# A change to a kernel

A Trainium2 kernel in Tile for eight cores. Each change is traced through the code before it is run; then its result is given, and at the end why.

## The inputs

From the reference program:

~~~python
kernel_name = 'mk_macaron_d1_jaxref_r2_a7ff87'
~~~

The reference program's inputs, by name, type and shape, before any split over the cores:

~~~text
L0_attn_x: bfloat16 [1, 4096, 1024]
L0_attn_W_in: bfloat16 [2048, 1024]
L0_attn_conv_w: bfloat16 [1024, 4]
L0_attn_conv_b: bfloat16 [1024]
L0_attn_W_xproj: bfloat16 [96, 1024]
L0_attn_W_dt: bfloat16 [1024, 64]
L0_attn_b_dt: bfloat16 [1024]
L0_attn_A_log: bfloat16 [1024, 16]
L0_attn_Dskip: bfloat16 [1024]
L0_attn_W_out: bfloat16 [1024, 1024]
L0_ffn_weight: bfloat16 [1024, 1024]
L0_ffn_bias: bfloat16 [1024]
~~~

## The kernel

This version passes the check below.

~~~python
from contextlib import ExitStack
import concourse.bass as bass
import concourse.tile as tile
from concourse import mybir
from concourse.masks import make_identity
F32 = mybir.dt.float32
BF16 = mybir.dt.bfloat16
F16 = mybir.dt.float16
ALU = mybir.AluOpType
AF = mybir.ActivationFunctionType
AX = mybir.AxisListType
P = 128
D = 1024
KB = D // P
NST = 16
NCH = 4
CT = 1024
GROUP = [list(range(8))]
LN_EPS = 1e-5
W_EPS = 1e-10
def input_shard_spec():
    ch = ("core_a", "core_b", "hbm")
    return {
        "L0_attn_W_in": (None, ch),
        "L0_attn_W_out": (None, ch),
        "L0_ffn_weight": (None, ch),
        "L0_attn_conv_w": (ch, None),
        "L0_attn_conv_b": (ch,),
        "L0_attn_W_xproj": (None, ch),
        "L0_attn_W_dt": (ch, None),
        "L0_attn_b_dt": (ch,),
        "L0_attn_A_log": (ch, None),
        "L0_attn_Dskip": (ch,),
    }
def kernel(tc, ins, outs):
    nc = tc.nc
    ins = {k: v[tuple(slice(None) for _ in v.shape)] for k, v in ins.items()}
    outs = [o[tuple(slice(None) for _ in o.shape)] for o in outs]
    pid = nc.sync.partition_id()
    x_d = ins["L0_attn_x"].rearrange("a t d -> (a t) d")
    out_d = outs[0].rearrange("a t d -> (a t) d")
    bc_d = [nc.dram_tensor(f"bc_scratch{c}", [96, CT], F16) for c in range(NCH)]
    with ExitStack() as es:
        const = es.enter_context(tc.tile_pool(name="const", bufs=1))
        work = es.enter_context(tc.tile_pool(name="work", bufs=2))
        stage = es.enter_context(tc.tile_pool(name="stage", bufs=4))
        scanp = es.enter_context(tc.tile_pool(name="scanp", bufs=3))
        bcp = es.enter_context(tc.tile_pool(name="bcp", bufs=2))
        psw = es.enter_context(tc.tile_pool(name="psw", bufs=2, space=bass.MemoryType.PSUM))
        psy = es.enter_context(tc.tile_pool(name="psy", bufs=1, space=bass.MemoryType.PSUM))
        es.enter_context(tc.manual_schedule())
        def bank(tag, shape=(P, 512), dtp=F32):
            return psw.tile(list(shape), dtp, name="ps_" + tag, tag=tag)
        open_now = [0]
        def collective(shared_outs, body, shared_ins=(), sems=1, stream=None, gap=1):
            while open_now[0]:
                yield
            open_now[0] = 1
            with tc.collective(
                replica_groups=GROUP, shared_outs=shared_outs, shared_ins=list(shared_ins), sems=sems, stream=stream
            ) as cc:
                for _ in range(gap):
                    yield
                body(cc)
            open_now[0] = 0
            yield
        def a2a(out, in_, out_sync=None):
            def body(cc):
                inc = cc.remote_dma_broadcast_einops(
                    out, in_, remote_sem=cc.sems[0], rearrange="R P S F -> S P R F"
                )
                cc.wait_inc(cc.sems[0], inc, acquire=[out])
            return collective([out], body)
        def allgather(out, in_, stream=None):
            def body(cc):
                inc = cc.remote_dma_broadcast_einops(
                    out, in_, remote_sem=cc.sems[0], repeat="R P F -> S P R F"
                )
                cc.wait_inc(cc.sems[0], inc, acquire=[out])
            return collective([out], body, stream=stream)
        def drain(*gens):
            for g in gens:
                for _ in g:
                    pass
        wfn = bcp.tile([P, KB, P], BF16, name="wfn", tag="cc")
        nc.sync.dma_start(wfn[:], ins["L0_ffn_weight"].rearrange("(b p) i -> p b i", p=P))
        xt = [stage.tile([P, D], BF16, name="xt") for _ in range(NCH)]
        nc.sync.dma_start(xt[0][:], x_d[bass.ds(pid * P, P), :])
        winn = bcp.tile([P, 2 * KB, P], BF16, name="winn", tag="bb")
        w_in = ins["L0_attn_W_in"].rearrange("(b p) i -> p b i", p=P)
        nc.sync.dma_start(winn[:, 0:KB, :], w_in[:, 0:KB, :])
        nc.sync.dma_start(winn[:, KB:, :], w_in[:, KB:, :])
        won = bcp.tile([P, KB, P], BF16, name="won", tag="cc")
        nc.sync.dma_start(won[:], ins["L0_attn_W_out"].rearrange("(b p) i -> p b i", p=P))
        for c in range(1, NCH):
            nc.sync.dma_start(xt[c][:], x_d[bass.ds(pid * P + c * CT, P), :])
        ident = const.tile([P, P], BF16, name="ident")
        make_identity(nc, ident[:])
        ones = const.tile([P, P], F32, name="ones")
        nc.vector.memset(ones[:], 1.0)
        mhalf = const.tile([P, 1], F32, name="mhalf")
        nc.vector.memset(mhalf[:], -0.5)
        ident16 = const.tile([P, P], F16, name="ident16")
        nc.vector.tensor_copy(ident16[:], ident[:])
        acc = const.tile([P, 1], F32, name="acc")
        nc.vector.tensor_reduce(acc[:], wfn[:], axis=AX.XY, op=ALU.add, apply_absolute_value=True)
        accs = const.tile([P, 8, 1], F32, name="accs")
        drain(allgather(accs[:], acc[:]))
        def norm(halves, scale_ap, name, dtp, tag):
            st = work.tile([P, 2, 6], F32, name="st")
            for h in range(2):
                nc.vector.bn_stats(st[:, h, :], halves[h])
            mv = work.tile([P, 2], F32, name="mv")
            nc.vector.bn_aggr(mv[:], st[:])
            rs = work.tile([P, 1], F32, name="rs")
            nc.vector.tensor_scalar(rs[:], mv[:, 1:2], LN_EPS, None, ALU.add)
            nc.gpsimd.tensor_tensor(rs[:], rs[:], mhalf[:], ALU.pow)
            yield
            if scale_ap is not None:
                nc.vector.tensor_scalar(rs[:], rs[:], scale_ap, None, ALU.mult)
            xn = work.tile([P, D], dtp, name="xn", bufs=1)
            for h in range(2):
                nc.vector.tensor_scalar(
                    xn[:, h * 512 : h * 512 + 512], halves[h], mv[:, 0:1], rs[:], ALU.subtract, ALU.mult
                )
            yield
            pt = bank(tag, (P, KB, P), dtp)
            idt = ident if dtp == BF16 else ident16
            for j in range(KB):
                nc.tensor.transpose(pt[:, j, :], xn[:, j * P : j * P + P], idt[:])
            yield
            xnT = work.tile([P, KB, P], dtp, name=name)
            nc.scalar.copy(xnT[:], pt[:])
            return xnT
        wfT = const.tile([P, KB, D], BF16, name="wfT")
        winu = const.tile([P, KB, D], BF16, name="winu")
        winz = const.tile([P, KB, D], BF16, name="winz")
        woutT = const.tile([P, KB, D], BF16, name="woutT")
        def transpose_shard(src, tag):
            pt = bank("pb", (P, KB, P), BF16)
            for j in range(KB):
                nc.tensor.transpose(pt[:, j, :], src[:, j, :], ident[:])
            sh_t = work.tile([P, D], BF16, name="wsh", tag=tag, bufs=1)
            nc.scalar.copy(sh_t[:], pt[:].rearrange("p b i -> p (b i)"))
            return sh_t
        accp = bank("pc")
        nc.tensor.matmul(accp[:, :8], ones[:], accs[:, :, 0], start=True, stop=True)
        tot = const.tile([P, 1], F32, name="tot")
        nc.vector.tensor_reduce(tot[:], accp[:, :8], axis=AX.X, op=ALU.add)
        th = const.tile([P, 1], F32, name="th")
        nc.vector.tensor_scalar(th[:], tot[:], 1.0 / (D * D), W_EPS, ALU.mult, ALU.add)
        nth = const.tile([P, 1], F32, name="nth")
        nc.vector.tensor_scalar_mul(nth[:], th[:], -0.5)
        nc.vector.tensor_scalar_mul(th[:], th[:], 0.5)
        tern = work.tile([P, KB, P], BF16, name="tern", tag="xnT")
        tl = work.tile([P, KB, P], BF16, name="tl", tag="x1nT")
        nc.vector.tensor_scalar(tl[:], wfn[:], nth[:], None, ALU.is_lt)
        for h in range(2):
            sl = slice(h * 4, h * 4 + 4)
            nc.vector.scalar_tensor_tensor(tern[:, sl, :], wfn[:, sl, :], th[:, 0:1], tl[:, sl, :], ALU.is_gt, ALU.subtract)
        sh = const.tile([P, 1], F32, name="sh")
        nc.vector.tensor_scalar_mul(sh[:], tot[:], 0.5 / (D * D))
        wsh = transpose_shard(tern, "x2")
        drain(allgather(wfT[:], wsh[:], stream="w"))
        wsh = transpose_shard(winn[:, 0:KB, :], "o")
        drain(allgather(winu[:], wsh[:], stream="w"))
        def load_col(name, key, w=1):
            raw = const.tile([P, w], BF16, name=name + "_r")
            src = ins[key]
            if w == 1:
                src = src.unsqueeze(1)
            nc.scalar.dma_start(raw[:], src)
            f = const.tile([P, w], F32, name=name)
            return raw, f
        biasr = const.tile([P, D], BF16, name="biasr")
        nc.vector.memset(biasr[:], 0.0)
        nc.scalar.dma_start(biasr[0:1, :], ins["L0_ffn_bias"].unsqueeze(0))
        e0 = const.tile([P, P], BF16, name="e0")
        nc.vector.memset(e0[:], 0.0)
        nc.vector.memset(e0[0:1, :], 0.5)
        cols = {}
        for name, key, w in (
            ("cw", "L0_attn_conv_w", 4), ("cb", "L0_attn_conv_b", 1), ("bdt", "L0_attn_b_dt", 1),
            ("alog", "L0_attn_A_log", NST), ("dsk", "L0_attn_Dskip", 1),
        ):
            cols[name] = load_col(name, key, w)
        wxn = const.tile([96, P], BF16, name="wxn")
        nc.scalar.dma_start(wxn[:], ins["L0_attn_W_xproj"])
        wdn = const.tile([P, 64], BF16, name="wdn")
        nc.scalar.dma_start(wdn[:], ins["L0_attn_W_dt"])
        wxT = const.tile([P, 96], BF16, name="wxT")
        wdT = const.tile([96, P], BF16, name="wdT")
        amat = const.tile([P, NST], F32, name="amat")
        cdiag = const.tile([P, 4, P], BF16, name="cdiag")
        ddiag = const.tile([P, P], BF16, name="ddiag")
        cw, cb, bdt, alog, dsk = (cols[k][1] for k in ("cw", "cb", "bdt", "alog", "dsk"))
        def small_consts():
            for raw, f in cols.values():
                nc.vector.tensor_copy(f[:], raw[:])
            nc.scalar.activation(amat[:], alog[:], AF.Exp)
            nc.vector.tensor_scalar_mul(amat[:], amat[:], -1.0)
            for k in range(4):
                nc.vector.tensor_scalar_mul(cdiag[:, k, :], ident[:], cw[:, k : k + 1])
            nc.vector.tensor_scalar_mul(ddiag[:], ident[:], dsk[:, 0:1])
            pt = bank("pb", (P, P), BF16)
            nc.tensor.transpose(pt[:, :96], wxn[:], ident[:96, :96])
            nc.scalar.copy(wxT[:], pt[:, :96])
            pt2 = bank("pb", (P, P), BF16)
            nc.tensor.transpose(pt2[:64, :], wdn[:], ident[:])
            nc.vector.memset(wdT[:], 0.0)
            nc.scalar.copy(wdT[:64, :], pt2[:64, :])
        def halves_of(t):
            return [t[:, 0:512], t[:, 512:1024]]
        def ffn_half(src, xnT, h, tag):
            sl = slice(h * 512, h * 512 + 512)
            ps = bank(tag)
            nc.tensor.matmul(ps[:], e0[:], biasr[:, sl], start=True, stop=False)
            nc.tensor.matmul(ps[:], ident[:], src[:, sl], start=False, stop=False)
            for k in range(KB):
                nc.tensor.matmul(ps[:], xnT[:, k, :], wfT[:, k, sl], start=False, stop=(k == KB - 1))
            return ps
        x1nTs, ubufs, zTs, ucs, dts, dtus, yps = {}, {}, {}, {}, {}, {}, {}
        def proj_half(w, x1nT, h, tag):
            ps = bank(tag, (P, 4, P))
            for j in range(4):
                ob = h * 4 + j
                for k in range(KB):
                    nc.tensor.matmul(
                        ps[:, j, :], w[:, k, ob * P : ob * P + P], x1nT[:, k, :], start=(k == 0), stop=(k == KB - 1)
                    )
            return ps
        def stage_a(c):
            x1 = xt[c]
            xnT = yield from norm(halves_of(x1), sh[:, 0:1], "xnT", BF16, "pa")
            yield
            pss = [ffn_half(x1, xnT, 0, "pa")]
            yield
            pss.append(ffn_half(x1, xnT, 1, "pa"))
            nc.scalar.copy(x1[:, 0:512], pss[0][:])
            yield
            nc.scalar.copy(x1[:, 512:1024], pss[1][:])
            x1nT = yield from norm([p[:] for p in pss], None, "x1nT", F16, "pa")
            x1nTs[c] = x1nT
            yield
            uT = work.tile([P, KB, P], F16, name="uT", bufs=1)
            p0 = proj_half(winu, x1nT, 0, "pa")
            yield
            p1 = proj_half(winu, x1nT, 1, "pa")
            nc.scalar.copy(uT[:, 0:4, :], p0[:])
            yield
            nc.scalar.copy(uT[:, 4:8, :], p1[:])
            ub = work.tile([P, 16 + CT], F16, name="ub")
            ubufs[c] = ub
            yield from a2a(ub[:, 16:].rearrange("p (r f) -> p r f", r=8), uT[:])
        zps = {}
        def stage_z(c, fin=True):
            zps[c] = [proj_half(winz, x1nTs[c], 0, "pc")]
            yield
            zps[c].append(proj_half(winz, x1nTs[c], 1, "pc"))
            yield
            if fin:
                silu_z(c)
                yield
        def silu_z(c):
            zT = stage.tile([P, KB, P], F16, name="zT", bufs=3)
            zTs[c] = zT
            for h in range(2):
                nc.scalar.activation(zT[:, h * 4 : h * 4 + 4, :], zps[c][h][:], AF.Silu)
        def stage_b(c, with_z=True):
            ub = ubufs[c]
            if c == 0:
                nc.vector.memset(ub[:, 0:16], 0.0)
            else:
                nc.vector.tensor_copy(ub[:, 0:16], ubufs[c - 1][:, CT : CT + 16])
            pcv = []
            for h in range(2):
                ps = bank("pb")
                for k in range(4):
                    o = 13 + k + h * 512
                    nc.tensor.matmul(ps[:], cdiag[:, k, :], ub[:, o : o + 512], start=(k == 0), stop=(k == 3))
                pcv.append(ps)
            if with_z:
                yield from stage_z(c, False)
            else:
                yield
            uc = work.tile([P, CT], F16, name="uc")
            ucs[c] = uc
            for h in range(2):
                nc.scalar.activation(uc[:, h * 512 : h * 512 + 512], pcv[h][:], AF.Silu, bias=cb[:, 0:1])
            if with_z:
                silu_z(c)
            yield
            pxs = []
            for h in range(2):
                ps = bank("pb")
                nc.tensor.matmul(ps[:96, :], wxT[:], uc[:, h * 512 : h * 512 + 512], start=True, stop=True)
                pxs.append(ps)
            yield
            pr = work.tile([96, CT], F16, name="pr", tag="prx", bufs=1)
            for h in range(2):
                nc.scalar.copy(pr[:, h * 512 : h * 512 + 512], pxs[h][:96, :])
            shd = work.tile([12, CT], F16, name="shd", bufs=1)
            def rs_body(cc):
                inc = cc.remote_dma_broadcast_einops(
                    shd[:], pr[:], remote_sem=cc.sems[0], reduce="R (S p) f -> S p f", op=ALU.add
                )
                cc.wait_inc(cc.sems[0], inc, acquire=[shd[:]], acquire_for_writing=[pr[:]])
            yield from collective([shd[:]], rs_body, shared_ins=[pr[:]])
            xd = work.tile([96, CT], F16, name="xd", tag="prx", bufs=1)
            bcd = bc_d[c][:, :]
            def ag_body(cc):
                s0, s1 = cc.sems
                i0 = cc.remote_dma_broadcast_einops(xd[:], shd[:], remote_sem=s0, repeat="R p f -> S (R p) f")
                i1 = cc.remote_dma_broadcast_einops(bcd, shd[:], remote_sem=s1, repeat="R p f -> S (R p) f")
                cc.wait_inc(s0, i0, acquire=[xd[:]])
                cc.wait_inc(s1, i1, acquire=[bcd])
            yield from collective([xd[:], bcd], ag_body, sems=2)
            yield
            dt = work.tile([P, CT], F32, name="dt")
            dts[c] = dt
            pds = []
            for h in range(2):
                ps = bank("pb")
                nc.tensor.matmul(ps[:], wdT[:], xd[:, h * 512 : h * 512 + 512], start=True, stop=True)
                pds.append(ps)
            yield
            for h in range(2):
                nc.scalar.activation(dt[:, h * 512 : h * 512 + 512], pds[h][:], AF.Softplus, bias=bdt[:, 0:1])
            yield
            dtu = work.tile([P, CT], BF16, name="dtu")
            nc.vector.tensor_tensor(dtu[:], uc[:], dt[:], ALU.mult)
            dtus[c] = dtu
            yield
        def stage_c(c):
            py = yps[c]
            yT = work.tile([P, CT], BF16, name="yT", tag="yT", bufs=1)
            for h in range(2):
                nc.scalar.copy(yT[:, h * 512 : h * 512 + 512], py[:, h * 512 : h * 512 + 512])
            yr = work.tile([P, 8, P], BF16, name="yr", tag="yr", bufs=1)
            yield from a2a(yr[:], yT[:].rearrange("p (s f) -> p s f", s=8))
            yg = yr
            nc.vector.tensor_tensor(yg[:], yr[:], zTs[c][:], ALU.mult)
            yield
            x2 = work.tile([P, D], BF16, name="x2", tag="x2", bufs=1)
            pss = []
            for h in range(2):
                sl = slice(h * 512, h * 512 + 512)
                ps = bank("pc")
                nc.tensor.matmul(ps[:], ident[:], xt[c][:, sl], start=True, stop=False)
                for k in range(KB):
                    nc.tensor.matmul(ps[:], yg[:, k, :], woutT[:, k, sl], start=False, stop=(k == KB - 1))
                pss.append(ps)
                if h == 1:
                    nc.scalar.copy(x2[:, 0:512], pss[0][:])
                yield
            nc.scalar.copy(x2[:, 512:1024], pss[1][:])
            xnT = yield from norm(halves_of(x2), sh[:, 0:1], "xnT", BF16, "pc")
            yield
            o = work.tile([P, D], BF16, name="o", tag="o", bufs=1)
            p0 = ffn_half(x2, xnT, 0, "pc")
            yield
            p1 = ffn_half(x2, xnT, 1, "pc")
            nc.scalar.copy(o[:, 0:512], p0[:])
            yield
            nc.scalar.copy(o[:, 512:1024], p1[:])
            for h in range(2):
                sl = slice(h * 512, h * 512 + 512)
                og = work.tile([P, 8, 512], BF16, name="og", bufs=1)
                yield from allgather(og[:], o[:, sl])
                nc.sync.dma_start(
                    out_d[c * CT : c * CT + CT, sl].rearrange("(r p) f -> p r f", p=P), og[:]
                )
        bbs, ccs, das, bs, hcs, hstate = {}, {}, {}, {}, {}, {}
        NG = NCH * NST
        def load_bb(q):
            if q >= NG // 4:
                return
            c, n = q // 4, q % 4 * 4
            bb = bcp.tile([P, 4, CT], F16, name="bb", tag="bb")
            nc.sync.dma_start(bb[:], bc_d[c][64 + n : 68 + n, :].partition_broadcast(P))
            bbs[q] = bb
        def load_cc(q):
            if q >= NG // 4:
                return
            c, n = q // 4, q % 4 * 4
            cc = bcp.tile([P, 4, CT], F16, name="cc", tag="cc")
            nc.sync.dma_start(cc[:], bc_d[c][80 + n : 84 + n, :].partition_broadcast(P))
            ccs[q] = cc
        def pre(g):
            if g >= NG:
                return
            c, n = g // NST, g % NST
            da = scanp.tile([P, CT], F32, name="da", bufs=4)
            nc.scalar.activation(da[:], dts[c][:], AF.Exp, scale=amat[:, n : n + 1])
            das[g] = da
            b = scanp.tile([P, CT], BF16, name="b", bufs=4)
            eng = nc.gpsimd if n % 8 in (2, 4, 7) else nc.vector
            eng.tensor_tensor(b[:], dtus[c][:], bbs[g // 4][:, n % 4, :], ALU.mult)
            bs[g] = b
        def scan(g):
            c, n = g // NST, g % NST
            if n == 0:
                hstate[c] = work.tile([P, NST], F32, name="hs")
            hh = scanp.tile([P, CT], BF16, name="hh")
            init = 0.0 if c == 0 else hstate[c - 1][:, n : n + 1]
            nc.vector.tensor_tensor_scan(hh[:], das.pop(g)[:], bs.pop(g)[:], init, ALU.mult, ALU.add)
            hc = scanp.tile([P, CT], BF16, name="hc", bufs=4)
            nc.gpsimd.tensor_tensor(hc[:], hh[:], ccs[g // 4][:, n % 4, :], ALU.mult)
            if c < NCH - 1:
                nc.gpsimd.tensor_copy(hstate[c][:, n : n + 1], hh[:, CT - 1 : CT])
            hcs[g] = hc
        def ysum(g):
            c, n = g // NST, g % NST
            if n == 0:
                py = psy.tile([P, CT], F32, name="py")
                yps[c] = py
                for h in range(2):
                    sl = slice(h * 512, h * 512 + 512)
                    nc.tensor.matmul(py[:, sl], ddiag[:], ucs[c][:, sl], start=True, stop=False)
            hc = hcs.pop(g)
            for h in range(2):
                sl = slice(h * 512, h * 512 + 512)
                nc.tensor.matmul(yps[c][:, sl], ident[:], hc[:, sl], start=False, stop=(n == NST - 1))
        def seq(*gens):
            for g in gens:
                yield from g
        def step(gens):
            for g in list(gens):
                if next(g, StopIteration) is StopIteration:
                    gens.remove(g)
        small_consts()
        drain(stage_a(0))
        b0 = stage_b(0, with_z=False)
        a1 = stage_a(1)
        for _ in range(4):
            next(b0)
        live = [b0, a1]
        rest = []
        def weights_late():
            w1 = transpose_shard(winn[:, KB:, :], "yT")
            w2 = transpose_shard(won, "yr")
            yield
            yield from allgather(winz[:], w1[:], stream="w")
            yield from allgather(woutT[:], w2[:], stream="w")
        while b0 in live:
            step(live)
        load_bb(0)
        load_cc(0)
        pre(0)
        pre(1)
        sides = live
        wl = weights_late()
        for g in range(NG + 2):
            c, n = g // NST, g % NST
            if n % 4 == 2 and g < NG:
                load_bb(g // 4 + 1)
                load_cc(g // 4 + 1)
            pre(g + 2)
            if g < NG:
                scan(g)
            if g >= 2:
                ysum(g - 2)
            if c == 0:
                if n == 0:
                    sides = [seq(a1, stage_a(2)), wl]
                if n == 5:
                    sides.insert(0, seq(stage_z(0), stage_b(1)))
                if n < 6:
                    step(sides)
            elif c < NCH and n == 0:
                if c + 1 < NCH:
                    sides.insert(0, stage_b(c + 1))
                if c + 2 < NCH:
                    sides.append(stage_a(c + 2))
            if n == 1 and c >= 1:
                sides.append(stage_c(c - 1))
            step(sides)
            if c < NCH and n == 13:
                drain(*[s for s in sides[:1]]) if c + 1 < NCH else None
        drain(*sides)
~~~

## The check

Each version is built for the chip and then run in the instruction-level simulator with its race detector on. The run must end, and the outputs must be finite and agree with the reference within bounds. A version can fail by a data race, a semaphore race, a deadlock, NaN or inf, wrong values, a read of memory that it has not written, or a refusal by the build. The simulator fills memory that was never written with NaN and refuses most reads of bytes that still belong to an earlier tile. Tile gives a tile its slot at its first write; tiles of one tag take their slots in the order in which the code first writes them, while other ready work may be reordered; a deadlock over slots is found when the kernel is built.

## Change 1, to the kernel above

~~~diff
--- before.py
+++ after.py
@@ -51,37 +51,91 @@
         es.enter_context(tc.manual_schedule())
         def bank(tag, shape=(P, 512), dtp=F32):
             return psw.tile(list(shape), dtp, name="ps_" + tag, tag=tag)
-        open_now = [0]
-        def collective(shared_outs, body, shared_ins=(), sems=1, stream=None, gap=1):
-            while open_now[0]:
-                yield
-            open_now[0] = 1
+        free = {"PE": 0.0, "ACT": 0.0, "DVE": 0.0, "POOL": 0.0, "DMA": 0.0}
+        ev = {}
+        land = {"m": 0.0, "w": 0.0}
+        agents = []
+        state = {"lock": None, "table": None}
+        HOP = 0.2
+        class Op:
+            def __init__(self, eng, dur=0.0, deps=(), sets=None, lat=0.0, table=None, lock=None, unlock=None, at=0.0):
+                self.alts = [(eng, dur, 0.0)] if isinstance(eng, str) else eng
+                self.deps, self.sets, self.lat, self.table = deps, sets, lat, table
+                self.lock, self.unlock, self.at = lock, unlock, at
+        class Agent:
+            def __init__(self, gen, prio):
+                self.gen, self.prio, self.last = gen, prio, 0.0
+                self.req = next(gen)
+            def best(self):
+                r = self.req
+                t = max(self.last if r.deps == () else 0.0, r.at)
+                for d in r.deps:
+                    if d not in ev:
+                        return None
+                    t = max(t, ev[d])
+                if r.lock is not None:
+                    if state["lock"] is not None:
+                        return None
+                    t = max(t, land[r.lock])
+                out = None
+                for eng, dur, pen in r.alts:
+                    d = dur
+                    if eng == "ACT" and r.table and r.table != state["table"]:
+                        d += 1.3
+                    start = max(t, free[eng])
+                    key = start + d + pen
+                    if out is None or key < out[0]:
+                        out = (key, start, d, eng)
+                return out
+        chosen = {}
+        def run(until=None):
+            while agents:
+                pick = None
+                for a in agents:
+                    b = a.best()
+                    if b is None:
+                        continue
+                    k = (b[1], a.prio)
+                    if pick is None or k < pick[0]:
+                        pick = (k, a, b)
+                assert pick is not None, [a.req.deps for a in agents]
+                _, a, (_, start, d, eng) = pick
+                r = a.req
+                free[eng] = start + d
+                a.last = start + d + r.lat + HOP
+                if r.sets:
+                    ev[r.sets] = a.last
+                if eng == "ACT" and r.table:
+                    state["table"] = r.table
+                if r.lock is not None:
+                    state["lock"] = a
+                if r.unlock:
+                    state["lock"] = None
+                    land[r.unlock] = a.last
+                chosen["eng"] = eng
+                try:
+                    a.req = next(a.gen)
+                except StopIteration:
+                    agents.remove(a)
+        def collective(shared_outs, body, name, lat=2.2, shared_ins=(), sems=1, stream=None, after=None):
+            yield Op("POOL", 0.15, deps=(after,) if after else (), lat=1.2, lock=stream or "m")
             with tc.collective(
                 replica_groups=GROUP, shared_outs=shared_outs, shared_ins=list(shared_ins), sems=sems, stream=stream
             ) as cc:
-                for _ in range(gap):
-                    yield
+                yield Op("POOL", 0.15, sets=name, lat=lat, unlock=stream or "m")
                 body(cc)
-            open_now[0] = 0
-            yield
-        def a2a(out, in_, out_sync=None):
+        def send_op(out, in_, acquire=None, **kw):
             def body(cc):
-                inc = cc.remote_dma_broadcast_einops(
-                    out, in_, remote_sem=cc.sems[0], rearrange="R P S F -> S P R F"
-                )
+                inc = cc.remote_dma_broadcast_einops(out, in_, remote_sem=cc.sems[0], **kw)
                 cc.wait_inc(cc.sems[0], inc, acquire=[out])
-            return collective([out], body)
-        def allgather(out, in_, stream=None):
-            def body(cc):
-                inc = cc.remote_dma_broadcast_einops(
-                    out, in_, remote_sem=cc.sems[0], repeat="R P F -> S P R F"
-                )
-                cc.wait_inc(cc.sems[0], inc, acquire=[out])
-            return collective([out], body, stream=stream)
-        def drain(*gens):
-            for g in gens:
-                for _ in g:
-                    pass
+            return body
+        def a2a(out, in_, name, after=None):
+            return collective([out], send_op(out, in_, rearrange="R P S F -> S P R F"), name, after=after)
+        def allgather(out, in_, name, stream=None, lat=4.0, after=None):
+            return collective([out], send_op(out, in_, repeat="R P F -> S P R F"), name, stream=stream, lat=lat, after=after)
+        def drain(g):
+            for _ in g:
+                pass
         wfn = bcp.tile([P, KB, P], BF16, name="wfn", tag="cc")
         nc.sync.dma_start(wfn[:], ins["L0_ffn_weight"].rearrange("(b p) i -> p b i", p=P))
         xt = [stage.tile([P, D], BF16, name="xt") for _ in range(NCH)]
@@ -105,31 +159,42 @@
         acc = const.tile([P, 1], F32, name="acc")
         nc.vector.tensor_reduce(acc[:], wfn[:], axis=AX.XY, op=ALU.add, apply_absolute_value=True)
         accs = const.tile([P, 8, 1], F32, name="accs")
-        drain(allgather(accs[:], acc[:]))
-        def norm(halves, scale_ap, name, dtp, tag):
-            st = work.tile([P, 2, 6], F32, name="st")
+        drain(allgather(accs[:], acc[:], "accs"))
+        def norm(halves, scale_ap, name, dtp, tag, key, on_act, deps=()):
+            yield Op("DVE", 1.65, deps=deps)
+            st = work.tile([P, 2, 6], F32, name="st" + tag)
             for h in range(2):
                 nc.vector.bn_stats(st[:, h, :], halves[h])
-            mv = work.tile([P, 2], F32, name="mv")
+            mv = work.tile([P, 2], F32, name="mv" + tag)
             nc.vector.bn_aggr(mv[:], st[:])
-            rs = work.tile([P, 1], F32, name="rs")
+            rs = work.tile([P, 1], F32, name="rs" + tag)
             nc.vector.tensor_scalar(rs[:], mv[:, 1:2], LN_EPS, None, ALU.add)
+            yield Op("POOL", 0.45)
             nc.gpsimd.tensor_tensor(rs[:], rs[:], mhalf[:], ALU.pow)
-            yield
+            yield Op("DVE", 0.4 if on_act else 0.9)
             if scale_ap is not None:
                 nc.vector.tensor_scalar(rs[:], rs[:], scale_ap, None, ALU.mult)
-            xn = work.tile([P, D], dtp, name="xn", bufs=1)
-            for h in range(2):
-                nc.vector.tensor_scalar(
-                    xn[:, h * 512 : h * 512 + 512], halves[h], mv[:, 0:1], rs[:], ALU.subtract, ALU.mult
-                )
-            yield
+            xn = work.tile([P, D], dtp, name="xn" + tag, bufs=1)
+            if on_act:
+                nm = work.tile([P, 1], F32, name="nm" + tag)
+                nc.vector.tensor_scalar(nm[:], mv[:, 0:1], -1.0, rs[:], ALU.mult, ALU.mult)
+                yield Op("ACT", 1.0)
+                for h in range(2):
+                    nc.scalar.activation(
+                        xn[:, h * 512 : h * 512 + 512], halves[h], AF.Identity, bias=nm[:], scale=rs[:]
+                    )
+            else:
+                for h in range(2):
+                    nc.vector.tensor_scalar(
+                        xn[:, h * 512 : h * 512 + 512], halves[h], mv[:, 0:1], rs[:], ALU.subtract, ALU.mult
+                    )
+            yield Op("PE", 0.7)
             pt = bank(tag, (P, KB, P), dtp)
             idt = ident if dtp == BF16 else ident16
             for j in range(KB):
                 nc.tensor.transpose(pt[:, j, :], xn[:, j * P : j * P + P], idt[:])
-            yield
-            xnT = work.tile([P, KB, P], dtp, name=name)
+            yield Op("ACT", 0.9, sets=key)
+            xnT = work.tile([P, KB, P], dtp, name=name, bufs=2 if name == "x1nT" else 1)
             nc.scalar.copy(xnT[:], pt[:])
             return xnT
         wfT = const.tile([P, KB, D], BF16, name="wfT")
@@ -152,7 +217,7 @@
         nth = const.tile([P, 1], F32, name="nth")
         nc.vector.tensor_scalar_mul(nth[:], th[:], -0.5)
         nc.vector.tensor_scalar_mul(th[:], th[:], 0.5)
-        tern = work.tile([P, KB, P], BF16, name="tern", tag="xnT")
+        tern = work.tile([P, KB, P], BF16, name="tern", tag="xnTa", bufs=1)
         tl = work.tile([P, KB, P], BF16, name="tl", tag="x1nT")
         nc.vector.tensor_scalar(tl[:], wfn[:], nth[:], None, ALU.is_lt)
         for h in range(2):
@@ -161,9 +226,11 @@
         sh = const.tile([P, 1], F32, name="sh")
         nc.vector.tensor_scalar_mul(sh[:], tot[:], 0.5 / (D * D))
         wsh = transpose_shard(tern, "x2")
-        drain(allgather(wfT[:], wsh[:], stream="w"))
-        wsh = transpose_shard(winn[:, 0:KB, :], "o")
-        drain(allgather(winu[:], wsh[:], stream="w"))
+        drain(allgather(wfT[:], wsh[:], "wfT", stream="w"))
+        wsh = transpose_shard(winn[:, 0:KB, :], "xnTc")
+        drain(allgather(winu[:], wsh[:], "winu", stream="w"))
+        wshz = transpose_shard(winn[:, KB:, :], "yT")
+        wsho = transpose_shard(won, "yr")
         def load_col(name, key, w=1):
             raw = const.tile([P, w], BF16, name=name + "_r")
             src = ins[key]
@@ -229,73 +296,80 @@
                         ps[:, j, :], w[:, k, ob * P : ob * P + P], x1nT[:, k, :], start=(k == 0), stop=(k == KB - 1)
                     )
             return ps
-        def stage_a(c):
+        def stage_a(c, gate=()):
+            k = f"a{c}"
             x1 = xt[c]
-            xnT = yield from norm(halves_of(x1), sh[:, 0:1], "xnT", BF16, "pa")
-            yield
+            xnT = yield from norm(halves_of(x1), sh[:, 0:1], "xnTa", BF16, "pa", k + "xn", False, deps=gate)
+            yield Op("PE", 2.9, deps=(k + "xn", "wfT"), sets=k + "f0")
             pss = [ffn_half(x1, xnT, 0, "pa")]
-            yield
+            yield Op("PE", 2.9, deps=(k + "xn",), sets=k + "f1")
             pss.append(ffn_half(x1, xnT, 1, "pa"))
+            yield Op("ACT", 0.5, deps=(k + "f0",))
             nc.scalar.copy(x1[:, 0:512], pss[0][:])
-            yield
+            yield Op("ACT", 0.5, deps=(k + "f1",))
             nc.scalar.copy(x1[:, 512:1024], pss[1][:])
-            x1nT = yield from norm([p[:] for p in pss], None, "x1nT", F16, "pa")
+            x1nT = yield from norm([p[:] for p in pss], None, "x1nT", F16, "pa", k + "x1n", True, deps=(k + "f1",))
             x1nTs[c] = x1nT
-            yield
             uT = work.tile([P, KB, P], F16, name="uT", bufs=1)
+            yield Op("PE", 2.6, deps=(k + "x1n", "winu"), sets=k + "u0")
             p0 = proj_half(winu, x1nT, 0, "pa")
-            yield
+            yield Op("PE", 2.6, deps=(k + "x1n",), sets=k + "u1")
             p1 = proj_half(winu, x1nT, 1, "pa")
+            yield Op("ACT", 0.5, deps=(k + "u0",))
             nc.scalar.copy(uT[:, 0:4, :], p0[:])
-            yield
+            yield Op("ACT", 0.5, deps=(k + "u1",), sets=k + "u")
             nc.scalar.copy(uT[:, 4:8, :], p1[:])
             ub = work.tile([P, 16 + CT], F16, name="ub")
             ubufs[c] = ub
-            yield from a2a(ub[:, 16:].rearrange("p (r f) -> p r f", r=8), uT[:])
+            yield from a2a(ub[:, 16:].rearrange("p (r f) -> p r f", r=8), uT[:], k + "ub", after=k + "u")
         zps = {}
-        def stage_z(c, fin=True):
-            zps[c] = [proj_half(winz, x1nTs[c], 0, "pc")]
-            yield
-            zps[c].append(proj_half(winz, x1nTs[c], 1, "pc"))
-            yield
+        def stage_z(c, fin, gate=()):
+            k = f"z{c}"
+            yield Op("PE", 2.6, deps=gate + ("winz",), sets=k + "0")
+            zps[c] = [proj_half(winz, x1nTs[c], 0, "pa")]
+            yield Op("PE", 2.6, sets=k + "1")
+            zps[c].append(proj_half(winz, x1nTs[c], 1, "pa"))
             if fin:
+                yield Op("ACT", 1.14, table="silu", sets=k)
                 silu_z(c)
-                yield
         def silu_z(c):
             zT = stage.tile([P, KB, P], F16, name="zT", bufs=3)
             zTs[c] = zT
             for h in range(2):
                 nc.scalar.activation(zT[:, h * 4 : h * 4 + 4, :], zps[c][h][:], AF.Silu)
-        def stage_b(c, with_z=True):
+        def stage_b(c, with_z=True, gate=()):
+            k = f"b{c}"
+            yield Op("DVE", 0.1, deps=gate + (f"a{c}ub",))
             ub = ubufs[c]
             if c == 0:
                 nc.vector.memset(ub[:, 0:16], 0.0)
             else:
                 nc.vector.tensor_copy(ub[:, 0:16], ubufs[c - 1][:, CT : CT + 16])
+            yield Op("PE", 2.6, sets=k + "cv")
             pcv = []
             for h in range(2):
                 ps = bank("pb")
-                for k in range(4):
-                    o = 13 + k + h * 512
-                    nc.tensor.matmul(ps[:], cdiag[:, k, :], ub[:, o : o + 512], start=(k == 0), stop=(k == 3))
+                for kk in range(4):
+                    o = 13 + kk + h * 512
+                    nc.tensor.matmul(ps[:], cdiag[:, kk, :], ub[:, o : o + 512], start=(kk == 0), stop=(kk == 3))
                 pcv.append(ps)
-            if with_z:
-                yield from stage_z(c, False)
-            else:
-                yield
+            yield Op(
+                "ACT", 2.3 if with_z else 1.14, table="silu", deps=(k + "cv",) + ((f"z{c}1",) if with_z else ()),
+                sets=k + "silu",
+            )
             uc = work.tile([P, CT], F16, name="uc")
             ucs[c] = uc
             for h in range(2):
                 nc.scalar.activation(uc[:, h * 512 : h * 512 + 512], pcv[h][:], AF.Silu, bias=cb[:, 0:1])
             if with_z:
                 silu_z(c)
-            yield
+            yield Op("PE", 0.6)
             pxs = []
             for h in range(2):
                 ps = bank("pb")
                 nc.tensor.matmul(ps[:96, :], wxT[:], uc[:, h * 512 : h * 512 + 512], start=True, stop=True)
                 pxs.append(ps)
-            yield
+            yield Op("ACT", 1.0, sets=k + "pr")
             pr = work.tile([96, CT], F16, name="pr", tag="prx", bufs=1)
             for h in range(2):
                 nc.scalar.copy(pr[:, h * 512 : h * 512 + 512], pxs[h][:96, :])
@@ -305,7 +379,7 @@
                     shd[:], pr[:], remote_sem=cc.sems[0], reduce="R (S p) f -> S p f", op=ALU.add
                 )
                 cc.wait_inc(cc.sems[0], inc, acquire=[shd[:]], acquire_for_writing=[pr[:]])
-            yield from collective([shd[:]], rs_body, shared_ins=[pr[:]])
+            yield from collective([shd[:]], rs_body, k + "rs", lat=2.5, shared_ins=[pr[:]])
             xd = work.tile([96, CT], F16, name="xd", tag="prx", bufs=1)
             bcd = bc_d[c][:, :]
             def ag_body(cc):
@@ -314,167 +388,166 @@
                 i1 = cc.remote_dma_broadcast_einops(bcd, shd[:], remote_sem=s1, repeat="R p f -> S (R p) f")
                 cc.wait_inc(s0, i0, acquire=[xd[:]])
                 cc.wait_inc(s1, i1, acquire=[bcd])
-            yield from collective([xd[:], bcd], ag_body, sems=2)
-            yield
-            dt = work.tile([P, CT], F32, name="dt")
-            dts[c] = dt
+            yield from collective([xd[:], bcd], ag_body, k + "ag", lat=3.0, sems=2)
+            yield Op("PE", 0.6)
             pds = []
             for h in range(2):
                 ps = bank("pb")
                 nc.tensor.matmul(ps[:], wdT[:], xd[:, h * 512 : h * 512 + 512], start=True, stop=True)
                 pds.append(ps)
-            yield
+            yield Op("ACT", 1.14, table="softplus", sets=k + "dt")
+            dt = work.tile([P, CT], F32, name="dt")
+            dts[c] = dt
             for h in range(2):
                 nc.scalar.activation(dt[:, h * 512 : h * 512 + 512], pds[h][:], AF.Softplus, bias=bdt[:, 0:1])
-            yield
+            yield Op("DVE", 1.14, sets=k + "dtu")
             dtu = work.tile([P, CT], BF16, name="dtu")
             nc.vector.tensor_tensor(dtu[:], uc[:], dt[:], ALU.mult)
             dtus[c] = dtu
-            yield
         def stage_c(c):
+            k = f"c{c}"
+            yield Op("ACT", 1.0, deps=(f"y{c * NST + NST - 1}",), sets=k + "y")
             py = yps[c]
             yT = work.tile([P, CT], BF16, name="yT", tag="yT", bufs=1)
             for h in range(2):
                 nc.scalar.copy(yT[:, h * 512 : h * 512 + 512], py[:, h * 512 : h * 512 + 512])
             yr = work.tile([P, 8, P], BF16, name="yr", tag="yr", bufs=1)
-            yield from a2a(yr[:], yT[:].rearrange("p (s f) -> p s f", s=8))
-            yg = yr
-            nc.vector.tensor_tensor(yg[:], yr[:], zTs[c][:], ALU.mult)
-            yield
+            yield from a2a(yr[:], yT[:].rearrange("p (s f) -> p s f", s=8), k + "a2a")
+            yield Op("DVE", 0.7, deps=(k + "a2a", f"z{c}" if c < 2 else f"b{c}silu"), sets=k + "yg")
+            nc.vector.tensor_tensor(yr[:], yr[:], zTs[c][:], ALU.mult)
             x2 = work.tile([P, D], BF16, name="x2", tag="x2", bufs=1)
             pss = []
             for h in range(2):
                 sl = slice(h * 512, h * 512 + 512)
+                yield Op("PE", 2.7, deps=(k + "yg", "woutT"), sets=k + f"o{h}")
                 ps = bank("pc")
                 nc.tensor.matmul(ps[:], ident[:], xt[c][:, sl], start=True, stop=False)
-                for k in range(KB):
-                    nc.tensor.matmul(ps[:], yg[:, k, :], woutT[:, k, sl], start=False, stop=(k == KB - 1))
+                for kk in range(KB):
+                    nc.tensor.matmul(ps[:], yr[:, kk, :], woutT[:, kk, sl], start=False, stop=(kk == KB - 1))
                 pss.append(ps)
-                if h == 1:
-                    nc.scalar.copy(x2[:, 0:512], pss[0][:])
-                yield
-            nc.scalar.copy(x2[:, 512:1024], pss[1][:])
-            xnT = yield from norm(halves_of(x2), sh[:, 0:1], "xnT", BF16, "pc")
-            yield
-            o = work.tile([P, D], BF16, name="o", tag="o", bufs=1)
+            for h in range(2):
+                yield Op("ACT", 0.5, deps=(k + f"o{h}",), sets=k + f"x{h}")
+                nc.scalar.copy(x2[:, h * 512 : h * 512 + 512], pss[h][:])
+            xnT = yield from norm(halves_of(x2), sh[:, 0:1], "xnTc", BF16, "pc", k + "xn", False, deps=(k + "x1",))
+            o = x2
+            yield Op("PE", 2.9, deps=(k + "xn",), sets=k + "f0")
             p0 = ffn_half(x2, xnT, 0, "pc")
-            yield
+            yield Op("PE", 2.9, deps=(k + "xn",), sets=k + "f1")
             p1 = ffn_half(x2, xnT, 1, "pc")
-            nc.scalar.copy(o[:, 0:512], p0[:])
-            yield
-            nc.scalar.copy(o[:, 512:1024], p1[:])
-            for h in range(2):
+            for h, p in enumerate((p0, p1)):
+                yield Op("ACT", 0.5, deps=(k + f"f{h}",), sets=k + f"e{h}")
+                nc.scalar.copy(o[:, h * 512 : h * 512 + 512], p[:])
                 sl = slice(h * 512, h * 512 + 512)
                 og = work.tile([P, 8, 512], BF16, name="og", bufs=1)
-                yield from allgather(og[:], o[:, sl])
+                yield from allgather(og[:], o[:, sl], k + f"g{h}", lat=4.0)
+                yield Op("DMA", 3.2, lat=2.0)
                 nc.sync.dma_start(
                     out_d[c * CT : c * CT + CT, sl].rearrange("(r p) f -> p r f", p=P), og[:]
                 )
         bbs, ccs, das, bs, hcs, hstate = {}, {}, {}, {}, {}, {}
         NG = NCH * NST
-        def load_bb(q):
-            if q >= NG // 4:
-                return
-            c, n = q // 4, q % 4 * 4
-            bb = bcp.tile([P, 4, CT], F16, name="bb", tag="bb")
-            nc.sync.dma_start(bb[:], bc_d[c][64 + n : 68 + n, :].partition_broadcast(P))
-            bbs[q] = bb
-        def load_cc(q):
-            if q >= NG // 4:
-                return
-            c, n = q // 4, q % 4 * 4
-            cc = bcp.tile([P, 4, CT], F16, name="cc", tag="cc")
-            nc.sync.dma_start(cc[:], bc_d[c][80 + n : 84 + n, :].partition_broadcast(P))
-            ccs[q] = cc
-        def pre(g):
-            if g >= NG:
-                return
-            c, n = g // NST, g % NST
-            da = scanp.tile([P, CT], F32, name="da", bufs=4)
-            nc.scalar.activation(da[:], dts[c][:], AF.Exp, scale=amat[:, n : n + 1])
-            das[g] = da
-            b = scanp.tile([P, CT], BF16, name="b", bufs=4)
-            eng = nc.gpsimd if n % 8 in (2, 4, 7) else nc.vector
-            eng.tensor_tensor(b[:], dtus[c][:], bbs[g // 4][:, n % 4, :], ALU.mult)
-            bs[g] = b
-        def scan(g):
-            c, n = g // NST, g % NST
-            if n == 0:
-                hstate[c] = work.tile([P, NST], F32, name="hs")
-            hh = scanp.tile([P, CT], BF16, name="hh")
-            init = 0.0 if c == 0 else hstate[c - 1][:, n : n + 1]
-            nc.vector.tensor_tensor_scan(hh[:], das.pop(g)[:], bs.pop(g)[:], init, ALU.mult, ALU.add)
-            hc = scanp.tile([P, CT], BF16, name="hc", bufs=4)
-            nc.gpsimd.tensor_tensor(hc[:], hh[:], ccs[g // 4][:, n % 4, :], ALU.mult)
-            if c < NCH - 1:
-                nc.gpsimd.tensor_copy(hstate[c][:, n : n + 1], hh[:, CT - 1 : CT])
-            hcs[g] = hc
-        def ysum(g):
-            c, n = g // NST, g % NST
-            if n == 0:
-                py = psy.tile([P, CT], F32, name="py")
-                yps[c] = py
+        def loads_agent():
+            for q in range(NG // 4):
+                c, n = q // 4, q % 4 * 4
+                deps = (f"b{c}ag",)
+                yield Op("DMA", 3.2, deps=deps + ((f"b_{4 * q - 5}",) if q >= 2 else ()), lat=2.0, sets=f"bb{q}")
+                bb = bcp.tile([P, 4, CT], F16, name="bb", tag="bb")
+                nc.sync.dma_start(bb[:], bc_d[c][64 + n : 68 + n, :].partition_broadcast(P))
+                bbs[q] = bb
+                yield Op("DMA", 3.2, deps=deps + ((f"hc{4 * q - 5}",) if q >= 2 else ()), lat=2.0, sets=f"cc{q}")
+                cc = bcp.tile([P, 4, CT], F16, name="cc", tag="cc")
+                nc.sync.dma_start(cc[:], bc_d[c][80 + n : 84 + n, :].partition_broadcast(P))
+                ccs[q] = cc
+        NDA, NB, NHH, NHC = 4, 4, 3, 4
+        def da_agent():
+            for g in range(NG):
+                c, n = g // NST, g % NST
+                yield Op(
+                    "ACT", 1.04, deps=(f"b{c}dt",) + ((f"s{g - NDA}",) if g >= NDA else ()), table="exp", sets=f"da{g}"
+                )
+                da = scanp.tile([P, CT], F32, name="da", bufs=NDA)
+                nc.scalar.activation(da[:], dts[c][:], AF.Exp, scale=amat[:, n : n + 1])
+                das[g] = da
+        def b_agent():
+            for g in range(NG):
+                c, n = g // NST, g % NST
+                yield Op(
+                    [("POOL", 2.13, 0.0), ("DVE", 0.6, 2.0)],
+                    deps=(f"b{c}dtu", f"bb{g // 4}") + ((f"s{g - NB}",) if g >= NB else ()), sets=f"b_{g}",
+                )
+                eng = nc.gpsimd if chosen["eng"] == "POOL" else nc.vector
+                b = scanp.tile([P, CT], BF16, name="b", bufs=NB)
+                eng.tensor_tensor(b[:], dtus[c][:], bbs[g // 4][:, n % 4, :], ALU.mult)
+                bs[g] = b
+        def s_agent():
+            for g in range(NG):
+                c, n = g // NST, g % NST
+                yield Op(
+                    "DVE", 2.26, deps=(f"da{g}", f"b_{g}") + ((f"hc{g - NHH}",) if g >= NHH else ()), sets=f"s{g}"
+                )
+                if n == 0 and c < NCH - 1:
+                    hstate[c] = work.tile([P, NST], F32, name="hs")
+                hh = scanp.tile([P, CT], BF16, name="hh", bufs=NHH)
+                init = 0.0 if c == 0 else hstate[c - 1][:, n : n + 1]
+                nc.vector.tensor_tensor_scan(hh[:], das.pop(g)[:], bs.pop(g)[:], init, ALU.mult, ALU.add)
+                hcs[g] = hh
+        def hc_agent():
+            for g in range(NG):
+                c, n = g // NST, g % NST
+                yield Op(
+                    "POOL", 2.2, deps=(f"s{g}", f"cc{g // 4}") + ((f"y{g - NHC}",) if g >= NHC else ()), sets=f"hc{g}"
+                )
+                hh = hcs[g]
+                hc = scanp.tile([P, CT], BF16, name="hc", bufs=NHC)
+                nc.gpsimd.tensor_tensor(hc[:], hh[:], ccs[g // 4][:, n % 4, :], ALU.mult)
+                if c < NCH - 1:
+                    nc.gpsimd.tensor_copy(hstate[c][:, n : n + 1], hh[:, CT - 1 : CT])
+                hcs[g] = hc
+        def y_agent():
+            for g in range(NG):
+                c, n = g // NST, g % NST
+                yield Op("PE", 0.6, deps=(f"hc{g}",) + ((f"c{c - 1}y",) if n == 0 and c else ()), sets=f"y{g}")
+                if n == 0:
+                    py = psy.tile([P, CT], F32, name="py")
+                    yps[c] = py
+                    for h in range(2):
+                        sl = slice(h * 512, h * 512 + 512)
+                        nc.tensor.matmul(py[:, sl], ddiag[:], ucs[c][:, sl], start=True, stop=False)
+                hc = hcs.pop(g)
                 for h in range(2):
                     sl = slice(h * 512, h * 512 + 512)
-                    nc.tensor.matmul(py[:, sl], ddiag[:], ucs[c][:, sl], start=True, stop=False)
-            hc = hcs.pop(g)
-            for h in range(2):
-                sl = slice(h * 512, h * 512 + 512)
-                nc.tensor.matmul(yps[c][:, sl], ident[:], hc[:, sl], start=False, stop=(n == NST - 1))
+                    nc.tensor.matmul(yps[c][:, sl], ident[:], hc[:, sl], start=False, stop=(n == NST - 1))
         def seq(*gens):
             for g in gens:
                 yield from g
-        def step(gens):
-            for g in list(gens):
-                if next(g, StopIteration) is StopIteration:
-                    gens.remove(g)
+        def start_of(c):
+            return (f"s{c * NST}",)
         small_consts()
-        drain(stage_a(0))
-        b0 = stage_b(0, with_z=False)
-        a1 = stage_a(1)
-        for _ in range(4):
-            next(b0)
-        live = [b0, a1]
-        rest = []
-        def weights_late():
-            w1 = transpose_shard(winn[:, KB:, :], "yT")
-            w2 = transpose_shard(won, "yr")
-            yield
-            yield from allgather(winz[:], w1[:], stream="w")
-            yield from allgather(woutT[:], w2[:], stream="w")
-        while b0 in live:
-            step(live)
-        load_bb(0)
-        load_cc(0)
-        pre(0)
-        pre(1)
-        sides = live
-        wl = weights_late()
-        for g in range(NG + 2):
-            c, n = g // NST, g % NST
-            if n % 4 == 2 and g < NG:
-                load_bb(g // 4 + 1)
-                load_cc(g // 4 + 1)
-            pre(g + 2)
-            if g < NG:
-                scan(g)
-            if g >= 2:
-                ysum(g - 2)
-            if c == 0:
-                if n == 0:
-                    sides = [seq(a1, stage_a(2)), wl]
-                if n == 5:
-                    sides.insert(0, seq(stage_z(0), stage_b(1)))
-                if n < 6:
-                    step(sides)
-            elif c < NCH and n == 0:
-                if c + 1 < NCH:
-                    sides.insert(0, stage_b(c + 1))
-                if c + 2 < NCH:
-                    sides.append(stage_a(c + 2))
-            if n == 1 and c >= 1:
-                sides.append(stage_c(c - 1))
-            step(sides)
-            if c < NCH and n == 13:
-                drain(*[s for s in sides[:1]]) if c + 1 < NCH else None
-        drain(*sides)
+        ev["wfT"], ev["winu"] = 8.0, 14.0
+        ev["start"] = 0.0
+        az = seq(
+            stage_a(0, gate=("start",)),
+            stage_a(1, gate=("b0cv",)),
+            stage_z(0, True, gate=start_of(0)),
+            stage_z(1, True, gate=start_of(0)),
+            stage_a(2, gate=start_of(0)),
+            stage_z(2, False, gate=start_of(1)),
+            stage_a(3, gate=("b2silu",)),
+            stage_z(3, False, gate=start_of(2)),
+        )
+        bch = seq(
+            stage_b(0, False),
+            stage_b(1, False, gate=("b0dtu",)),
+            stage_b(2, True, gate=start_of(1)),
+            stage_b(3, True, gate=start_of(2)),
+        )
+        wch = seq(
+            allgather(winz[:], wshz[:], "winz", stream="w", lat=7.0, after="s0"),
+            allgather(woutT[:], wsho[:], "woutT", stream="w", lat=7.0),
+        )
+        for gen, prio in (
+            (bch, 0), (seq(*(stage_c(c) for c in range(NCH))), 1), (az, 2), (s_agent(), 3), (hc_agent(), 4),
+            (b_agent(), 5), (da_agent(), 6), (y_agent(), 7), (loads_agent(), 8), (wch, 9),
+        ):
+            agents.append(Agent(gen, prio))
+        run()
~~~

### Trace

1. The diff, hunk by hunk:
 - `step`/`open_now` become a host-side list scheduler: `Op`, `Agent`, `run`, with `ev`, one `state["lock"]`, and `land` for streams m and w.
 - `norm`: tags split by `tag` (stpa/stpc, mvpa/mvpc, rspa/rspc, xnpa/xnpc), new `nm`, an ACT Identity branch; result tags xnTa, xnTc (bufs 1), x1nT (bufs 2).
 - Weights: `tern` goes to tag xnTa, the winu shard to xnTc; `wshz` and `wsho` are transposed early into yT and yr.
 - `stage_a`: gates. `stage_z`: PSUM tag pc becomes pa. `stage_b`: no longer emits z itself.
 - `stage_c`: `yg` becomes `yr`, `o = x2`, tag o is gone.
 - The main loop becomes agents for loads, da, b, s, hc and y.

2. Does the build's Python run? `run` picks an Op, records its event, then `next(a.gen)` emits the code after that yield. An event therefore exists only with its instructions emitted in that same turn. `Agent.__init__` advances each generator to its first yield; nothing is emitted before it in `norm`, `collective` or the agents. `chosen["eng"]` is read directly after the b Op was picked.

3. Can `assert pick is not None` fire? First trips: `start` allows a0; a0 sets `a0ub`; b0 follows; `b0cv` frees a1; `b0ag` frees bb0 and cc0; `b0dt` and `b0dtu` free da0 and b_0; then s0, hc0, y0. `s0` frees winz, z0, z1 and a2. `b0dtu` with `a1ub` frees b1. Middle: y16 needs `c0y`, which needs only y15. y32 needs `c1y`, so all of stage_c(0), which needs `z0` and `woutT`; both are gated by s0. b2 silu needs `z21`, gated by s16; a3 needs `b2silu`; z3 needs s32; b3 needs `a3ub` and `z31`; s48 needs b3. No cycle. Keys such as "z0" and "z01" do not collide.

4. Can the lock stick? The first Op sets `state["lock"] = a`; the second, with `unlock`, has no lock and empty deps, so it is always eligible. Clearing precedes `next`, but body and context exit run in that same `next`, before another pick. Only one collective is open at a time, as `open_now` had it.

5. Scan pools. da has 4 slots and depends on `s{g-4}`; b likewise; hh has 3 and s depends on `hc{g-3}`; hc has 4 and depends on `y{g-4}`. For g=4, da4 follows s0, the last reader of da0. For bb, q=2 reuses bb0's slot, last read by b_3; `4*q-5` is 3. For cc, hc3. For q=15 it is 55 = 4*13+3. bb1 needs winn's slot and cc0/cc1 those of wfn and won; all their transposes are now emitted early.

6. State across chunks. s16 reads `hstate[0][:, 0:1]`, written after hc0; s16 depends on hc13, and the single hc agent emits in order, so the write is emitted. hs2 needs hs0 free: its readers are s16 to s31, and its first write is at hc32 after s32. Chunk 3 makes no hs and reads hs2.

7. Two-slot chunk tiles. uc2 needs uc0's last reader, the ddiag matmul in y0; b2 is gated by s16, which needs hc13, hence y9. dt2 and dtu2 need da15 and b_15, both before s15. Chunk 3 repeats this through s32. prx and shd stay serial inside the one `bch` sequence.

8. ub2 takes ub0's slot, whose last reader is b1's tail copy. Can a2's a2a be emitted first? az emits a1, z0 (waiting for winz, 7 us modelled), z1, then the whole of a2. b1's copy needs `b0dtu` and `a1ub` only and wins DVE ties with priority 0. It comes tens of modelled microseconds earlier. ub3 is gated by `b2silu`, after b2's copy and conv.

9. x1nT has two slots: tl, x1nT0, x1nT1. x1nT2 reuses x1nT0, after z0 in the same sequence; x1nT3 follows z1. zT3 is the fourth of 3 slots and needs c0's multiply emitted. That multiply follows y15 and one a2a; b3 waits for s32, `a3ub` and `z31`, over 16 scans of 2.26 later. There is no hard edge, but the gap is wide.

10. PSUM: 2+2+2 banks plus 2 for py, eight in all. pa is now used by stage_a and stage_z, serial in az. z2 holds both pa banks until b2's `silu_z`; would a3 ask earlier? Its first Op carries `gate=("b2silu",)`, so no. z0 and z1 finish with their own Silu. pb serves bch, pc serves stage_c. py1 follows `c0y`, the copy out of py0. Each output fits one bank: 512 fp32, or 1024 two-byte elements.

11. Early shards: yT holds `wshz` until the winz allgather, yr holds `wsho` until woutT. stage_c(0) writes yT after y15. The allgathers go out from s0, at roughly 1.5 and 10 modelled microseconds, while y15 is 15 scans later. Released before reuse. The details of stream "w" inside `tc.collective` are not printed, but the stream had been used the same way around these two gathers.

12. `o = x2`: does the e0 copy destroy an input? `ffn_half` half 0 reads `src[:, 0:512]`, half 1 the other columns; both, and the norm, are emitted before `nc.scalar.copy(o...)`. The g0 gather reads columns 0:512 while e1 writes 512:1024. The next x2 tile waits for the gathers' release. og has one slot, and its output DMA is emitted before the second gather opens.

13. ACT norm: `nm = mean * -1.0 * rs`; Identity gives `rs*x + nm = (x-mean)*rs`, the old value. The Trainium skill's ScalarE page allows scale and bias as per-partition pointers and PSUM inputs. The output is 2-byte in SBUF. `rs` is unscaled here since `scale_ap` is None. The mean is still in mvpa. Pool gets no PSUM operand: b, hc, `pow` and hstate all sit in SBUF.

14. Space, per partition at 32-byte padding. const: 71616. work: uT 2048, ub 4160, uc 4096, prx 2048, shd 2048, dt 8192, dtu 4096, yT, yr, x2 6144, og 8192, xnTa and xnTc 4096, x1nT 4096, xn pair 4096, hs 128, small norm tiles 576: 54016. stage 14336, scanp 38912, bcp 32768. The sum is 211648. The Trainium skill's SBUF page gives about 208 KiB usable, so about 1,200 bytes remain. Tag o's 2048 pays for the second xn; growth over the earlier version is about 320.

15. Engine queues: emission is one order in which each instruction follows its data producers, and steps 5 to 11 show the slot releases emitted first, so in-order queues cannot close a cycle. All cores emit the same order.

16. Weighing: no fault is met. The riskiest new access is z2's use of pa against a3, closed by `stage_a(3, gate=("b2silu",))`. What remains is a slot order resting on modelled time (zT3, ub2, yT, yr) and the narrow space. The forecast is a pass.

Verdict before the run: it passes the check (chance of passing: 77 in 100).

### Result

The version deadlocked.

~~~text
concourse.bass_interp.DeadlockException: Deadlock detected!
Tile py_885 (needed by I-886, InstMatmult from kernel.py::515) is waiting for a slot of tag 'py' (without tag= or offset=, a tile's tag is its name) of pool 'psy' (bufs=1); all of that tag's slots are held by py_648.
Tile yr_880 (needed by I-881, InstRemoteDMABroadcastHostgenTriggerAnt from kernel.py::122) is waiting for a slot of tag 'yr' (without tag= or offset=, a tile's tag is its name) of pool 'work' (bufs=1); all of that tag's slots are held by wsh_224.
Tile yT_877 (needed by I-878, InstTensorCopy from kernel.py::413) is waiting for a slot of tag 'yT' (without tag= or offset=, a tile's tag is its name) of pool 'work' (bufs=1); all of that tag's slots are held by wsh_213.
Tile bb_899 (needed by I-900, InstDMACopy from kernel.py::455) is waiting for a slot of tag 'bb' (without tag= or offset=, a tile's tag is its name) of pool 'bcp' (bufs=2); all of that tag's slots are held by bb_806, bb_834.
If the tiles on a line above must be live at the same time, raise bufs= for their tag or give some of them another tag.
Core 0, ins I-879, InstTensorCopy from kernel.py::413 deadlocked waiting for instruction I-878, InstTensorCopy from kernel.py::413 to start in instruction I-879
Core 0, ins I-882, InstRegisterAlu from kernel.py::122 deadlocked waiting for instruction I-881, InstRemoteDMABroadcastHostgenTriggerAnt from kernel.py::122 to start in instruction I-882
Core 0, ins I-884, InstTensorTensor from kernel.py::480 deadlocked waiting for instruction I-882, InstRegisterAlu from kernel.py::122 to start in instruction I-884
Core 0, ins I-887, InstMatmult from kernel.py::515 deadlocked waiting for instruction I-886, InstMatmult from kernel.py::515 to start in instruction I-887
Core 0, ins I-888, InstMatmult from kernel.py::519 deadlocked waiting for instruction I-887, InstMatmult from kernel.py::515 to start in instruction I-888
[cut]
~~~

## Trying a fix

`yT_877` waits for `wsh_213`, the shard `wshz`; `yr_880` waits for `wsh_224`, `wsho`. Their last readers, the `winz` and `woutT` gathers, were therefore not emitted before `stage_c(0)`. Its `tc.collective` broadcast I-881 (line 122) sits on Pool ahead of I-882 and I-884, so the gathers behind it can never release `yr`. The `py` and `bb` lines follow from that. `(wch, 9)` set it off: `run` breaks equal starts by priority, and `hc_agent` (4) and `b_agent` (5) ask for about 4.3 of POOL per 2.26 scan, so the gathers likely lost every tie. Step 11 took `after="s0"` for a start time. This repair puts the emitted gathers before `yT`, and takes a priority that cannot starve a lock holder. `zT` and `ub` slots rest on modelled time too; both get event edges.

~~~diff
--- before.py
+++ after.py
@@ -355,5 +355,6 @@
                 pcv.append(ps)
             yield Op(
-                "ACT", 2.3 if with_z else 1.14, table="silu", deps=(k + "cv",) + ((f"z{c}1",) if with_z else ()),
+                "ACT", 2.3 if with_z else 1.14, table="silu",
+                deps=(k + "cv",) + ((f"z{c}1",) if with_z else ()) + ((f"c{c - 3}yg",) if c >= 3 else ()),
                 sets=k + "silu",
             )
@@ -407,5 +408,5 @@
         def stage_c(c):
             k = f"c{c}"
-            yield Op("ACT", 1.0, deps=(f"y{c * NST + NST - 1}",), sets=k + "y")
+            yield Op("ACT", 1.0, deps=(f"y{c * NST + NST - 1}", "woutT"), sets=k + "y")
             py = yps[c]
             yT = work.tile([P, CT], BF16, name="yT", tag="yT", bufs=1)
@@ -531,5 +532,5 @@
             stage_z(0, True, gate=start_of(0)),
             stage_z(1, True, gate=start_of(0)),
-            stage_a(2, gate=start_of(0)),
+            stage_a(2, gate=start_of(0) + ("b1cv",)),
             stage_z(2, False, gate=start_of(1)),
             stage_a(3, gate=("b2silu",)),
@@ -548,5 +549,5 @@
         for gen, prio in (
             (bch, 0), (seq(*(stage_c(c) for c in range(NCH))), 1), (az, 2), (s_agent(), 3), (hc_agent(), 4),
-            (b_agent(), 5), (da_agent(), 6), (y_agent(), 7), (loads_agent(), 8), (wch, 9),
+            (b_agent(), 5), (da_agent(), 6), (y_agent(), 7), (loads_agent(), 8), (wch, -1),
         ):
             agents.append(Agent(gen, prio))
~~~

`woutT` is recorded in the turn that emits its gather, after the `winz` gather, so `yT` and `yr` cannot be first written earlier. Priority -1 wins Pool ties and keeps the lock short. The new edges close no cycle: both gathers need only `s0`, `b1cv` needs `b0dtu` and `a1ub`, and `c0yg` needs nothing of chunk 3. Hidden faults may still show in chunks 1 to 3 or the stream "w" overlap; the roughly 1,200 spare bytes are unchanged. A pass is likely. Chance of passing: 77 in 100.

The patched version passed the check.

The run confirms that the slot cycle is gone, though nothing ran on a chip. The patch cures it, giving up a `yT` copy emitted before the `woutT` gather. The `zT` and `ub` edges may be spare order. "about 4.3 of POOL" needs every `b` on Pool, but `("DVE", 0.6, 2.0)` lets it leave. "need only `s0`" omits the free lock. The `bb` line's cause is a guess.

## Why change 1 failed

The deciding rule is in `run`: an Op whose dependencies are met is only eligible, and the smallest `(b[1], a.prio)` is emitted. A shared one-slot tag adds no entry to `deps`. The messages show both shards still holding their slots with the `tc.collective` broadcast of stage_c(0) stuck at the front of Pool; that lost Pool ties kept the gathers back is read from the priorities and costs, since no schedule was printed. Before the change, `step(sides)` advanced `wl` from the first scans, while stage_c(0) joined `sides` only in the next chunk, so both weight gathers were in the queue before the tags were written again.

On a chip. The build stops while the instructions are being ordered, so no program exists and nothing reaches a chip.

The trace in hindsight. Step 11 visited the right buffers and went wrong: "The allgathers go out from s0, at roughly 1.5 and 10 modelled microseconds" and "Released before reuse". It took eligibility for emission and never played the Pool ties, although the printed priorities and Pool costs showed the starvation risk.

Step 8's "waiting for winz, 7 us modelled" likewise counts only the gather's latency and not the wait for its emission; its conclusion on `ub2` does not suffer, since a later `winz` only puts a2 later. Step 15's claim that slot releases are emitted first falls with step 11. Step 3 is right that the host assertion cannot fire on this: `c0y` needs only `y15`, which is why nothing held stage_c(0) back for the gathers.

Step 14's sum recounts to 211648 bytes, with about 1,200 left. Step 16's "no fault is met" and its choice of z2's use of pa as the riskiest access are wrong, although it did list `yT` among the orders that rest on modelled time. In the patched version `yT`, `zT3` and `ub2` each have an event that forces the old tile's last reader out first.

To carry over. When a list scheduler with priorities fixes the emission order and a one-slot tag is reused, check that the old tile's last reader is forced out before the new tile's first write. If only modelled time orders them, play the ties on the busiest engine.
